# A change to a kernel

A Trainium2 kernel in Tile. Each change is traced through the code before it is run; then its result is given, and at the end why.

## The inputs

The reference program's inputs, by name, type and shape:

~~~text
r_token_idx: int32 [16384, 32]
r_mh1_idx: int32 [16384, 20]
r_mh2_idx: int32 [16384, 20]
r_mh3_idx: int32 [16384, 20]
r_oh1_idx: int32 [16384]
r_oh2_idx: int32 [16384]
r_oh3_idx: int32 [16384]
r_oh4_idx: int32 [16384]
L0_rec_word_emb: float32 [50000, 300]
L0_rec_emb_mh1: float32 [1000, 64]
L0_rec_emb_mh2: float32 [5000, 64]
L0_rec_emb_mh3: float32 [10000, 64]
L0_rec_emb_oh1: float32 [100, 64]
L0_rec_emb_oh2: float32 [50, 64]
L0_rec_emb_oh3: float32 [20, 64]
L0_rec_emb_oh4: float32 [1000, 64]
L0_rec_wide_mh1: float32 [1000, 1]
L0_rec_wide_mh2: float32 [5000, 1]
L0_rec_wide_mh3: float32 [10000, 1]
L0_rec_wide_oh1: float32 [100, 1]
L0_rec_wide_oh2: float32 [50, 1]
L0_rec_wide_oh3: float32 [20, 1]
L0_rec_wide_oh4: float32 [1000, 1]
L0_rec_W1: float32 [748, 1024]
L0_rec_b1: float32 [1024]
L0_rec_W2: float32 [1024, 512]
L0_rec_b2: float32 [512]
L0_rec_W3: float32 [512, 256]
L0_rec_b3: float32 [256]
L0_rec_Wd: float32 [256, 1]
L0_rec_bd: float32 [1]
~~~

## The kernel

This version passes the check below.

~~~python
from contextlib import ExitStack
import concourse.bass as bass
import concourse.tile as tile
from concourse import mybir
from concourse.masks import make_identity
from concourse._compat import with_exitstack
F32 = mybir.dt.float32
BF16 = mybir.dt.bfloat16
FP8 = mybir.dt.float8e3
I32 = mybir.dt.int32
U32 = mybir.dt.uint32
U16 = mybir.dt.uint16
U8 = mybir.dt.uint8
SIZES = {F32: 4, I32: 4, U32: 4, BF16: 2, U16: 2, FP8: 1, U8: 1}
AF = mybir.ActivationFunctionType
ALU = mybir.AluOpType
AX = mybir.AxisListType
P = 128
N_TOK, TOK_D = 32, 300
N_MH, EMB = 20, 64
ROW = EMB + 1
D1, D2, D3 = 1024, 512, 256
TOK_GROUP = 2
TOK_LAG = 3
TOK_BUFS = 6
HOT_BUFS = 2
LANES = 8
WAKE = 27
EARLY = 3
BLOCK = 256
LAYER_TILES = 3
TWOS, ONES = 12, 8
SLOTS = 2 * LAYER_TILES
FRONT_STEPS = 24
FRONT_PACE = 2.0
TILE_STEPS = 10.4
TILE_STEPS_SUMS = 8.5
TILE_STEPS_LAST = 9.0
STORE_LAG = 2
HALF = P // 2
UPPER = 256.0
COUNT = 64.0
N_SMALL = 3 * N_MH + 4
ONEHOT = 6
SPLIT = 7
PART = 3 * SPLIT
STEPS = -(-HALF // ONEHOT)
TABLE_PACE = 1.5
LAYER_TIME = 2.5
SMALL = ("e1", "o4", "e2", "e3", "o1", "o2", "o3")
WIDE_IN_FRONT = ("mh1", "mh3", "oh2", "oh4")
COLUMN = {f: k * ROW for k, f in enumerate(("e1", "e2", "e3", "o1", "o2", "o3", "o4"))}
TOK_AT = 7 * ROW
WIDE_AT = COLUMN["o4"]
G_COLS = TOK_AT + TOK_D
IDX_MH = N_TOK
IDX_COLS = N_TOK + N_SMALL
class Instruction:
    __slots__ = ("emit", "sequencer", "stream", "tick", "waits", "known", "signals", "value", "batch")
    def __init__(self, emit, sequencer, stream):
        self.emit, self.sequencer, self.stream = emit, sequencer, stream
        self.signals = False
        self.batch = [self]
    def knows(self, stream):
        return self.tick if stream == self.stream else self.known.get(stream, 0)
class Queue:
    def __init__(self, program, name, engine):
        self.program, self.name, self.engine = program, name, engine
    def __getattr__(self, method):
        def record(*args, **operands):
            aps = [x for x in args if isinstance(x, bass.AP)]
            named = {k: x for k, x in operands.items() if isinstance(x, bass.AP)}
            outs = [named.pop("out")] if "out" in named else [aps.pop(0)]
            call = getattr(self.engine, method)
            return self.program.record(
                lambda: call(*args, **operands), self.name, self.name, aps + list(named.values()), outs
            )
        return record
class Program:
    def __init__(self, tc):
        self.tc, self.nc = tc, tc.nc
        self.engines = {
            "PE": self.nc.tensor,
            "DVE": self.nc.vector,
            "ACT": self.nc.scalar,
            "POOL": self.nc.gpsimd,
            "SP": self.nc.sync,
        }
        self.tensor, self.vector, self.scalar, self.gpsimd = (
            Queue(self, name, self.engines[name]) for name in ("PE", "DVE", "ACT", "POOL")
        )
        self.streams, self.in_order, self.ticks, self.members = {}, [], [], []
        for name in ("PE", "DVE", "ACT", "POOL"):
            self.stream(name, True)
        self.known = {name: {} for name in self.engines}
        self.accesses, self.program = {}, []
        self.lanes = 0
        self.taken = {}
    def stream(self, name, in_order=False):
        if name not in self.streams:
            self.streams[name] = len(self.in_order)
            self.in_order.append(in_order)
            self.ticks.append(0)
            self.members.append([])
        return self.streams[name]
    @staticmethod
    def region(ap):
        size = SIZES[ap.dtype]
        pitch = size_of(ap.tensor)
        at = int(ap.offset) * size
        p0, b0 = divmod(at, pitch)
        dims = [(int(step), int(n)) for step, n in ap.ap]
        span = sum((n - 1) * abs(step) for step, n in dims[1:])
        return p0, p0 + dims[0][1], b0, b0 + (span + 1) * size
    def record(self, emit, sequencer, stream, reads, writes, clear=(), batch=None):
        ins = Instruction(emit, sequencer, self.stream(stream))
        if batch is not None:
            batch.append(ins)
            ins.batch = batch
        needed = {}
        def need(other):
            other = other.batch[-1]
            if other.batch is ins.batch:
                return
            if other.stream == ins.stream and stream == "PE":
                return
            best = needed.get(other.stream)
            if best is None or best.tick < other.tick:
                needed[other.stream] = other
        regions = [(self.region(ap), ap.tensor.name, False) for ap in reads if on_chip(ap)]
        regions += [(self.region(ap), ap.tensor.name, True) for ap in writes if on_chip(ap)]
        for (p0, p1, b0, b1), name, write in regions:
            for (q0, q1, c0, c1, wrote, _), other in self.accesses.get(name, {}).items():
                if (write or wrote) and p0 < q1 and q0 < p1 and b0 < c1 and c0 < b1:
                    need(other)
            if name in self.taken and not write and sequencer != "PE":
                banks, bank = self.taken.pop(name)
                banks.free.append(bank)
        for other in clear:
            need(other)
        known = self.known[sequencer]
        waits = [o for s, o in needed.items() if known.get(s, 0) < o.tick]
        waits = [
            o
            for o in waits
            if not any(d is not o and d.knows(o.stream) >= o.tick for d in waits)
        ]
        if waits:
            known = dict(known)
            for o in waits:
                for s, tick in o.known.items():
                    if known.get(s, 0) < tick:
                        known[s] = tick
                known[o.stream] = max(known.get(o.stream, 0), o.tick)
                o.signals = True
            self.known[sequencer] = known
        ins.waits = waits
        self.ticks[ins.stream] += 1
        ins.tick = self.ticks[ins.stream]
        ins.known = known
        self.members[ins.stream].append(ins)
        for region, name, write in regions:
            p0, p1, b0, b1 = region
            held = self.accesses.setdefault(name, {})
            if write:
                for key in [
                    k for k in held if p0 <= k[0] and k[1] <= p1 and b0 <= k[2] and k[3] <= b1
                ]:
                    if held[key] is not ins:
                        del held[key]
        for region, name, write in regions:
            self.accesses[name][(*region, write, ins.stream)] = ins
        self.program.append(ins)
        return ins
    def dma(self, queue, lane=None, **operands):
        name = "SP" if queue is self.nc.sync else "ACT"
        clear = ()
        if lane is None:
            lane = f"lane{self.lanes % LANES}"
            self.lanes += 1
            before = self.members[self.stream(lane)]
            clear = before[-1:]
        out, in_ = operands["out"], operands["in_"]
        return self.record(lambda: queue.dma_start(**operands), name, lane, [in_], [out], clear)
    def gather(self, lane, out, table, index, batch, buffer):
        def emit():
            return self.nc.gpsimd.indirect_dma_start(
                out=out,
                out_offset=None,
                in_=table,
                in_offset=bass.IndirectOffsetOnAxis(ap=index, axis=0),
            )
        return self.record(emit, "POOL", lane, [index], [out if batch else buffer], batch=batch)
    def emit(self, last):
        semaphores = {}
        counts = [0] * len(self.in_order)
        def semaphore(s):
            if s not in semaphores:
                name = next(n for n, k in self.streams.items() if k == s)
                semaphores[s] = self.tc.alloc_semaphore(f"sem_{name}")
            return semaphores[s]
        for s, ordered in enumerate(self.in_order):
            if any(not ordered or i.signals for i in self.members[s]):
                semaphore(s)
        def wait(engine, waits):
            for k in range(0, len(waits), 2):
                ins = engine.wait_ge(semaphore(waits[k].stream), waits[k].value)
                for o in waits[k + 1 : k + 2]:
                    ins.wait_op(semaphore(o.stream), o.value, "sem-ge")
        with self.tc.tile_critical():
            for ins in self.program:
                engine, waits = self.engines[ins.sequencer], ins.waits
                wait(engine, waits[1:])
                made = ins.emit()
                for o in waits[:1]:
                    made.wait_op(semaphore(o.stream), o.value, "sem-ge")
                s = ins.stream
                if not self.in_order[s]:
                    counts[s] += 16
                    made.then_inc(semaphore(s), 16)
                elif ins.signals:
                    counts[s] += 1
                    made.then_inc(semaphore(s), 1)
                ins.value = counts[s]
                assert counts[s] < 32768
            wait(self.engines["SP"], last)
def size_of(tensor):
    n = 1
    for d in list(tensor.shape)[1:]:
        n *= int(d)
    return n * SIZES[tensor.dtype]
def on_chip(ap):
    return ap.space in (bass.MemoryType.SB, bass.MemoryType.PSUM)
class Banks:
    def __init__(self, program, pool, shape, name, bufs):
        self.program = program
        self.free = [
            pool.tile(shape, F32, name=f"{name}{k}", tag=f"{name}{k}") for k in range(bufs)
        ]
    def next(self):
        if not self.free:
            self.flush()
        bank = self.free.pop(0)
        self.program.taken[bank.tensor.name] = (self, bank)
        return bank
class Ring:
    def __init__(self, pool, shape, dtype, name, bufs):
        self.all = [
            pool.tile(shape, dtype, name=f"{name}{k}", tag=f"{name}{k}") for k in range(bufs)
        ]
        self.used = 0
    def next(self):
        self.used += 1
        return self.all[(self.used - 1) % len(self.all)]
    @property
    def slot(self):
        return (self.used - 1) % len(self.all)
@with_exitstack
def kernel_body(
    ctx: ExitStack,
    tc: tile.TileContext,
    idx: bass.AP,
    word: bass.AP,
    mh1: bass.AP,
    mh2: bass.AP,
    mh3: bass.AP,
    oh1: bass.AP,
    oh2: bass.AP,
    oh3: bass.AP,
    oh4: bass.AP,
    w1: bass.AP,
    b1: bass.AP,
    w2: bass.AP,
    b2: bass.AP,
    w3: bass.AP,
    b3: bass.AP,
    wd: bass.AP,
    bd: bass.AP,
    out: bass.AP,
):
    nc = tc.nc
    B = out.shape[0]
    NSUB, N = BLOCK // P, LAYER_TILES * P
    M1, M2, M3 = D1 // P, D2 // P, D3 // P
    NK = 6
    tables = {"e1": mh1, "o4": oh4, "e2": mh2, "e3": mh3, "o1": oh1, "o2": oh2, "o3": oh3}
    slices, n_h = {}, 0
    for f in SMALL:
        n = -(-tables[f].shape[0] // P)
        slices[f] = (n_h, n_h + n)
        n_h += n
    program = Program(tc)
    core, nc = nc, program
    pool = ctx.enter_context(tc.tile_pool(name="sbuf", bufs=1))
    psum = ctx.enter_context(tc.tile_pool(name="psum", bufs=1, space=bass.MemoryType.PSUM))
    def tile_of(shape, dtype, name):
        return pool.tile(shape, dtype, name=name, tag=name)
    tokp = Ring(pool, [P, TOK_GROUP * TOK_D], F32, "tok_rows", TOK_BUFS)
    idxp = Ring(pool, [P, NSUB, N_TOK], I32, "it", 4)
    ix_tile = tile_of([P, 2, N_SMALL], I32, "ix")
    low_tile = tile_of([P, max(2 * N_SMALL, n_h)], I32, "low")
    keys_tile = tile_of([P, max(4 * N_SMALL, n_h)], BF16, "keys")
    scp = Ring(pool, [P, P, 2, 2], BF16, "sc", 2)
    ohp = Ring(pool, [P, 2 * ONEHOT, n_h], BF16, "hot", HOT_BUFS)
    cp = Ring(pool, [P, n_h, HALF], U16, "cnt", 2)
    gp = Ring(pool, [P, G_COLS], F32, "g", 3)
    wp = Ring(pool, [P, 1], F32, "wide", 2)
    x_ring = tile_of([P, SLOTS, NK, P], F32, "x")
    shared = {
        "even": tile_of([P, max(M2 * N, PART * ROW)], F32, "even"),
        "odd": tile_of([P, max(M1 * N, PART * ROW)], F32, "odd"),
    }
    ps_h = Banks(program, psum, [P, 512], "ph", 2)
    ps_c = Banks(program, psum, [P, 2, 512], "pc", 2)
    pg_tile = psum.tile([P, 512], F32, name="pg", tag="pg")
    own = psum.tile([P, 512], F32, name="own", tag="own")
    chunk_rows = [
        [(0, 300, 428)],
        [(0, 428, 556)],
        [(0, 556, 684)],
        [(1, 684, 748), (1 + EMB, 0, TOK_D - 2 * P)],
        [(0, TOK_D - 2 * P, TOK_D - P)],
        [(0, TOK_D - P, TOK_D)],
    ]
    chunk_k = [max(at + b - a for at, a, b in rows) for rows in chunk_rows]
    chunk_at = [1, 1 + 2 * ROW, 1 + 4 * ROW, WIDE_AT, G_COLS - 2 * P, G_COLS - P]
    N_EARLY = 3
    def sync_dma(**operands):
        return program.dma(core.sync, **operands)
    ident = tile_of([P, P], F32, "ident")
    make_identity(nc, ident)
    ident_bf = tile_of([P, P], BF16, "ident_bf")
    nc.vector.tensor_copy(ident_bf, ident)
    scale = tile_of([P, NK], F32, "scale")
    nc.vector.memset(scale, 1.0)
    nc.vector.memset(scale[:, 0:1], 1.0 / N_MH)
    nc.vector.memset(scale[0:EMB, 1:2], 1.0 / N_MH)
    nc.vector.memset(scale[:, 4:6], 1.0 / N_TOK)
    nc.vector.tensor_reduce(scale[:, 3:4], ident[:, 0 : 1 + EMB], AX.X, ALU.add)
    nc.vector.tensor_scalar(
        scale[:, 3:4], scale[:, 3:4], 1.0 - 1.0 / N_TOK, 1.0 / N_TOK, op0=ALU.mult, op1=ALU.add
    )
    tok_sum = own[:, 128 : 128 + TOK_D]
    iota_i = low_tile[:, 0:n_h]
    nc.gpsimd.iota(iota_i, pattern=[[1, n_h]], base=0, channel_multiplier=0)
    iota_s = keys_tile[:, 0:n_h]
    nc.vector.tensor_copy(iota_s, iota_i)
    nc.vector.tensor_copy(own[:, 0 : n_h // 2], iota_s.bitcast(F32))
    iota = own[:, 0 : n_h // 2].bitcast(BF16)
    first = tile_of([P, 1, N_SMALL], I32, "first")
    lookups = [("e1", N_MH), ("e2", N_MH), ("e3", N_MH), ("o1", 1), ("o2", 1), ("o3", 1), ("o4", 1)]
    at = 0
    for f, n in lookups:
        nc.vector.memset(first[:, :, at : at + n], slices[f][0])
        at += n
    terms = tile_of([P, n_h, 3 * ROW], BF16, "terms")
    early_use = gp.all[-1]
    minus_count = early_use[:, 0 : P // 2].bitcast(BF16)
    nc.vector.tensor_single_scalar(minus_count, ident, -1.0 / COUNT, op=ALU.mult)
    zeros = early_use[:, P // 2 : P // 2 + ROW]
    nc.vector.memset(zeros, 0.0)
    def load_tables(part0, tag):
        raw = shared[tag][:, 0 : PART * ROW].rearrange("p (h d) -> p h d", d=ROW)
        for f in SMALL:
            table, (h0, h1) = tables[f], slices[f]
            full, rest = divmod(table.shape[0], P)
            a, b = max(h0, part0), min(h0 + full, part0 + PART)
            if a < b:
                sync_dma(
                    out=raw[:, a - part0 : b - part0, :],
                    in_=table[(a - h0) * P : (b - h0) * P, :].rearrange("(h p) d -> p h d", p=P),
                )
            if rest and part0 <= h0 + full < part0 + PART:
                sync_dma(out=raw[rest:P, h0 + full - part0, :], in_=zeros[rest:P, :])
                sync_dma(out=raw[0:rest, h0 + full - part0, :], in_=table[full * P :, :])
        return raw
    def convert_tables():
        tags = ("even", "odd")
        parts = range(0, n_h, PART)
        raws = [load_tables(parts[k], tags[k]) for k in range(2)]
        yield
        pieces = []
        for k, part0 in enumerate(parts):
            for at in range(part0, min(part0 + PART, n_h), SPLIT):
                pieces.append((k, at, min(at + SPLIT, part0 + PART, n_h)))
        def term(p, c):
            _, a, b = pieces[p]
            return terms[:, a:b, c * ROW : (c + 1) * ROW]
        def rows(p):
            k, a, b = pieces[p]
            return raws[k][:, a - parts[k] : b - parts[k], :]
        def make(p, c):
            if c == 0:
                nc.scalar.activation(term(p, 0), rows(p), AF.Copy, scale=COUNT)
                return
            _, a, b = pieces[p]
            left = ps_h.next()[:, 0 : (b - a) * ROW].rearrange("p (h d) -> p h d", d=ROW)
            nc.tensor.matmul(left, ident, rows(p), start=True, stop=False)
            for k in range(c):
                nc.tensor.matmul(left, minus_count, term(p, k), start=False, stop=(k == c - 1))
            nc.scalar.activation(term(p, c), left, AF.Copy, scale=COUNT)
        for step in range(len(pieces) + 2):
            for c in (2, 1, 0):
                if 0 <= step - c < len(pieces):
                    make(step - c, c)
            k, _, b = pieces[min(max(step - 2, 0), len(pieces) - 1)]
            if step >= 2 and b in parts and k + 2 < len(parts):
                raws.append(load_tables(parts[k + 2], tags[k % 2]))
            yield 1
    w1_sb = tile_of([P, NK, D1], F32, "w1_sb")
    w2_sb = tile_of([P, M1, D2], F32, "w2_sb")
    w3_sb = tile_of([P, M2, D3], F32, "w3_sb")
    wd_sb = tile_of([P, M3], F32, "wd_sb")
    b1_sb = tile_of([P, M1], F32, "b1_sb")
    b2_sb = tile_of([P, M2], F32, "b2_sb")
    b3_sb = tile_of([P, M3], F32, "b3_sb")
    bd_sb = tile_of([1, 1], F32, "bd_sb")
    def load_weights():
        nc.vector.memset(w1_sb[0:1, 3, :], 0.0)
        for k, rows in enumerate(chunk_rows):
            for at, a, b in rows:
                sync_dma(out=w1_sb[at : at + b - a, k, :], in_=w1[a:b, :])
        sync_dma(out=w2_sb, in_=w2.rearrange("(k p) m -> p k m", p=P))
        sync_dma(out=w3_sb, in_=w3.rearrange("(k p) m -> p k m", p=P))
        for sb, dram in ((wd_sb, wd), (b1_sb, b1), (b2_sb, b2), (b3_sb, b3), (bd_sb, bd)):
            sync_dma(out=sb, in_=dram)
    g_of = {}
    def features(t):
        if t not in g_of:
            g_of[t] = gp.next()
        return g_of[t]
    tiles_all = B // P
    n_groups = N_TOK // TOK_GROUP
    n_all = B // P * n_groups + TOK_LAG
    summed = set()
    token_indices = {}
    def add_up(t, q, rows):
        a, b = rows
        if q == 0:
            nc.vector.tensor_add(tok_sum, a, b)
        else:
            nc.vector.tensor_add(tok_sum, tok_sum, a)
            to = tok_sum
            if q == n_groups - 1:
                to = features(t)[:, TOK_AT:G_COLS]
                summed.add(t)
            nc.vector.tensor_add(to, tok_sum, b)
    def tokens():
        under_way = []
        for n in range(n_all):
            if n < n_all - TOK_LAG:
                t, q = divmod(n, n_groups)
                it = token_indices[t // NSUB][:, t % NSUB, :].bitcast(U32)
                tok_rows, batch = tokp.next(), []
                rows = []
                for r in range(TOK_GROUP):
                    j = q * TOK_GROUP + r
                    rows.append(tok_rows[:, r * TOK_D : (r + 1) * TOK_D])
                    program.gather(f"gather{tokp.slot}", rows[-1], word, it[:, j : j + 1], batch, tok_rows)
                under_way.append((t, q, rows))
            if n >= TOK_LAG:
                add_up(*under_way.pop(0))
            yield 1
    def load_indices(blk):
        b0 = blk * BLOCK
        it = idxp.next()
        sync_dma(
            out=it, in_=idx[b0 : b0 + BLOCK, 0:N_TOK].rearrange("(s p) c -> p s c", p=P)
        )
        ix = ix_tile
        sync_dma(
            out=ix, in_=idx[b0 : b0 + BLOCK, IDX_MH:IDX_COLS].rearrange("(p f) c -> p f c", f=2)
        )
        token_indices[blk] = it
        return ix
    def lookup_keys(ix):
        low = low_tile[:, 0 : 2 * N_SMALL].rearrange("p (w c) -> p w c", w=2)
        nc.vector.tensor_single_scalar(low, ix, P - 1, op=ALU.bitwise_and)
        nc.vector.tensor_single_scalar(ix, ix, 7, op=ALU.logical_shift_right)
        keys = keys_tile[:, 0 : 4 * N_SMALL].rearrange("p (w c) -> p w c", w=2)
        view = keys.rearrange("p w (f c) -> p w f c", f=2)
        nc.vector.tensor_copy(view[:, 0], low)
        nc.vector.tensor_add(view[:, 1], ix, first.to_broadcast([P, 2, N_SMALL]))
        return keys
    def key_columns(keys):
        two = ps_c.next()
        pk = two[:, 0, 0:P].bitcast(BF16).rearrange("p (w c) -> p w c", w=2)
        for w in range(2):
            nc.tensor.transpose(pk[:, w, :], keys[:, w, :], ident_bf)
        sc = scp.next()
        def evict():
            nc.vector.tensor_copy(
                sc.rearrange("p c w d -> p w c d"), pk.unsqueeze(3).to_broadcast([P, 2, P, 2])
            )
        return sc, evict
    def one_hots(sc, s, i):
        b = i * ONEHOT
        rows = min(ONEHOT, HALF - b)
        hot = ohp.next()
        shape = [P, 2 * rows, n_h // 2, 2]
        at = s * HALF + b
        nc.vector.tensor_tensor(
            hot[:, 0 : 2 * rows, :].rearrange("p i (n d) -> p i n d", d=2),
            iota.rearrange("p (n d) -> p n d", d=2).unsqueeze(1).to_broadcast(shape),
            sc[:, at : at + rows].rearrange("p b w d -> p (b w) d").unsqueeze(2).to_broadcast(shape),
            ALU.is_equal,
        )
        upper = hot.rearrange("p (k w) n -> p k w n", w=2)[HALF:P, 0:rows, 0, 0:P]
        nc.scalar.activation(upper, upper, AF.Copy, scale=UPPER)
        return hot
    def counts(cnt, hot, i):
        b = i * ONEHOT
        rows = min(ONEHOT, HALF - b)
        n = rows // 2
        pc = ps_c.next()
        for k in range(rows):
            at = k % n * n_h
            nc.tensor.matmul(
                pc[:, k // n, at : at + n_h], hot[:, 2 * k, 0:P], hot[:, 2 * k + 1, :], start=True, stop=True
            )
        nc.scalar.activation(
            cnt[:, :, b : b + rows].rearrange("l h (g k) -> l h g k", g=2),
            pc[:, :, 0 : n * n_h].rearrange("l g (k h) -> l h g k", h=n_h),
            AF.Copy,
        )
    def field_columns(g, pair):
        a, b = COLUMN[pair[0]], COLUMN[pair[-1]]
        by_field = g[:, 0:TOK_AT].rearrange("p (f d) -> p f d", d=ROW)
        return by_field[:, a // ROW : b // ROW + 1 : max((b - a) // ROW, 1)]
    def small_sums(t, cnt):
        by_slice = cnt.bitcast(FP8)
        for i in (0, 2, 4, 6):
            pair = SMALL[i : i + 2]
            n = len(pair)
            pg = pg_tile[:, 0 : 2 * 3 * ROW].rearrange("p (f d) -> p f d", f=2)
            def evict(pair=pair, n=n, pg=pg):
                nc.vector.tensor_reduce(
                    field_columns(features(t), pair),
                    pg[:, 0:n, :].rearrange("p f (c d) -> p f d c", c=3),
                    AX.X,
                    ALU.add,
                )
            for j, f in enumerate(pair):
                h0, h1 = slices[f]
                for h in range(h0, h1):
                    nc.tensor.matmul(
                        pg[:, j, :], by_slice[:, h, :], terms[:, h, :], start=(h == h0), stop=(h == h1 - 1)
                    )
                    yield evict if f == pair[-1] and h == h1 - 1 else None
    def wide_term(g):
        wide = wp.next()
        nc.vector.tensor_reduce(
            wide,
            g[:, 2 * ROW - 1 : 8 * ROW - 1].rearrange("p (c d) -> p c d", d=2 * ROW)[:, :, 0:2],
            AX.XY,
            ALU.add,
        )
        nc.vector.tensor_add(g[:, WIDE_AT : WIDE_AT + 1], wide, g[:, 0:1])
    class Block:
        def __init__(self, first, n):
            self.first, self.n, self.missing = first, n * P, NK * n
            at = first % SLOTS
            self.x = x_ring[:, at : at + n]
        def transpose(self, t, ks):
            at = t - self.first
            g = features(t)
            n = 3
            banks = len(ks) // n
            if banks > 1:
                two = ps_c.next()
            else:
                two = ps_h.next()[:, 0 : n * P].unsqueeze(1)
            pt = two[:, :, 0 : n * P].rearrange("p a (c b) -> p a c b", c=n)
            for j, k in enumerate(ks):
                c = chunk_at[k]
                nc.tensor.transpose(pt[:, j // n, j % n, :], g[:, c : c + P], ident)
            self.missing -= len(ks)
            def evict():
                nc.vector.tensor_tensor(
                    self.x[:, at, ks[0] : ks[-1] + 1, :].rearrange("p (a c) b -> p a c b", a=banks),
                    pt,
                    scale[:, ks[0] : ks[-1] + 1]
                    .rearrange("p (a c) -> p a c", a=banks)
                    .unsqueeze(3)
                    .to_broadcast([P, banks, n, P]),
                    ALU.mult,
                )
            return evict
        def chunk(self, k):
            return self.x[: chunk_k[k], :, k, :]
        def wide(self):
            return self.x[0:1, :, 3, :]
    def early_part(block):
        part = []
        for pair in range(2):
            two = ps_c.next()
            part += [two[:, 0, :], two[:, 1, :]]
        part.append(pg_tile)
        for m, to in enumerate(part):
            for k in range(N_EARLY):
                nc.tensor.matmul(
                    to[:, 0 : block.n],
                    w1_sb[: chunk_k[k], k, m * P : (m + 1) * P],
                    block.chunk(k)[:, 0],
                    start=(k == 0),
                    stop=False,
                )
        return part
    pending, rows_out, stores = [], [], []
    def flush_rows():
        while rows_out:
            rows_out.pop(0)()
    def flush_stores(all_of_them=False):
        for entry in list(stores):
            entry[0] -= 1
            if all_of_them or entry[0] < 0:
                stores.remove(entry)
                entry[1]()
    def flush_outputs():
        while pending:
            pending.pop(0)()
    ps_h.flush = flush_outputs
    def N_of(src):
        return src.shape[-1] * (src.shape[1] if len(src.shape) == 3 else 1)
    def layer(dst, weights, bias, srcs, n_out, part=None):
        n = N_of(srcs[0])
        for m in range(n_out):
            if rows_out:
                if m:
                    flush_rows()
                else:
                    flush_outputs()
            begun = part is not None and m < len(part)
            ph = part[m] if begun else ps_h.next()
            for k, src in enumerate(srcs):
                if begun and k < N_EARLY:
                    continue
                if k == len(srcs) - 1:
                    flush_outputs()
                to = ph[:, 0:n]
                if len(src.shape) == 3:
                    to = to.rearrange("p (a b) -> p a b", b=P)
                nc.tensor.matmul(
                    to,
                    weights[: src.shape[0], k, m * P : (m + 1) * P],
                    src,
                    start=(k == 0),
                    stop=(k == len(srcs) - 1),
                )
                if k < len(srcs) - 1:
                    yield 1
            def evict(m=m, ph=ph):
                nc.scalar.activation(dst()[:, m, 0:n], ph[:, 0:n], AF.Relu, bias=bias[:, m : m + 1])
            pending.append(evict)
            yield 1
    def mlp(block, part=None):
        n = block.n
        hidden = {}
        def h(name, m, tag):
            def get():
                if name not in hidden:
                    hidden[name] = shared[tag][:, 0 : m * N].rearrange("p (m n) -> p m n", m=m)
                return hidden[name]
            return get
        h1, h2, h3 = h("h1", M1, "odd"), h("h2", M2, "even"), h("h3", M3, "odd")
        yield from layer(h1, w1_sb, b1_sb, [block.chunk(k) for k in range(NK)], M1, part)
        yield from layer(h2, w2_sb, b2_sb, [h1()[:, k, 0:n] for k in range(M1)], M2)
        flush_outputs()
        yield from layer(h3, w3_sb, b3_sb, [h2()[:, k, 0:n] for k in range(M2)], M3)
        def finish():
            po = ps_h.next()
            po = po[0:1, 0:n].rearrange("o (a b) -> o a b", b=P)
            y = block.wide()
            nc.tensor.matmul(po, ident[0:1, 0:1], y, start=True, stop=False)
            for k in range(M3):
                nc.tensor.matmul(
                    po,
                    wd_sb[:, k : k + 1],
                    h3()[:, k, 0:n].rearrange("p (a b) -> p a b", b=P),
                    start=False,
                    stop=(k == M3 - 1),
                )
            nc.scalar.activation(y, po, AF.Sigmoid, bias=bd_sb)
            b0 = block.first * P
            def store():
                sync_dma(out=out[b0 : b0 + n, :].rearrange("(a b) o -> o a b", b=P), in_=y)
            stores.append([STORE_LAG, store])
        rows_out.append(finish)
    class Paced:
        def __init__(self, gen, size=1):
            self.gen, self.size, self.done = gen, size, 0
        def to(self, size):
            while self.done < size:
                work = next(self.gen, self)
                if work is self:
                    return
                self.done += (work or 0) * self.size
        def finish(self):
            for _ in self.gen:
                pass
    n_of = {f: slices[f][1] - slices[f][0] for f in SMALL}
    sizes_of_pairs = [sum(n_of[f] for f in SMALL[i : i + 2]) for i in (0, 2, 4, 6)]
    large = -(-sizes_of_pairs[1] // 6)
    early_sums = {1: sizes_of_pairs[0], 9: sizes_of_pairs[2], **{i: large for i in range(3, 7)}}
    early_sums[7] = sizes_of_pairs[1] - 5 * large
    late_sums = {2: large, 10: sizes_of_pairs[3]}
    sums_done = [0]
    for i in range(STEPS):
        sums_done.append(min(sums_done[-1] + early_sums.get(i, 0) + late_sums.get(i, 0), n_h))
    later = []
    def run_sums(gen, n, step, due):
        for _ in range(n):
            evict = next(gen, None)
            if evict:
                later.append((due, evict))
    def flush(step):
        for entry in [e for e in later if e[0] <= step]:
            later.remove(entry)
            entry[1]()
    tiles = B // P
    n_steps = tiles * STEPS + WAKE
    mlp_work = NK * M1 + M1 * M2 + M2 * M3
    sizes = [LAYER_TILES] * ((tiles - 2 * TWOS - ONES) // LAYER_TILES) + [2] * TWOS + [1] * ONES
    ends = [n for k, size in enumerate(sizes) for n in [sum(sizes[: k + 1])] * size]
    block_of = {}
    front = FRONT_STEPS * FRONT_PACE
    pace = (n_all - front) / (n_steps - FRONT_STEPS)
    def tokens_by(step):
        return min(FRONT_PACE * step, front + pace * (step - FRONT_STEPS))
    def speed(step):
        left = n_steps - step
        return 1 / (TILE_STEPS if left > WAKE else TILE_STEPS_SUMS if left > STEPS + EARLY else TILE_STEPS_LAST)
    def start(block):
        layers = Paced(mlp(block), LAYER_TIME * block.n / P)
        layers.total = mlp_work * layers.size
        return layers
    def block_for(t):
        if t not in block_of:
            n = ends[t] - t
            block = Block(t, n)
            block_of.update({t + k: block for k in range(n)})
        return block_of[t]
    ix = load_indices(0)
    toks = Paced(tokens())
    tables_on_chip = convert_tables()
    next(tables_on_chip)
    tables_on_chip = Paced(tables_on_chip)
    sc, evict = key_columns(lookup_keys(ix))
    evict()
    hot = one_hots(sc, 0, 0)
    layers, cnt, sums, waiting, complete = None, None, None, [], []
    for step in range(n_steps):
        t, i = divmod(step, STEPS)
        s = t % NSUB
        blk = t // NSUB + 1
        more = blk * NSUB < tiles
        if i == 0:
            sums = small_sums(t - 1, cnt) if 1 <= t <= tiles else None
            if t < tiles:
                if s == 0 and t:
                    sc = next_sc
                cnt = cp.next()
        if t < tiles:
            hot_now = hot
            if more and s == 0 and i == 0:
                ix = load_indices(blk)
            if more and s == 0 and i == 8:
                next_keys = lookup_keys(ix)
            if i < STEPS - 1:
                hot = one_hots(sc, s, i + 1)
            elif t + 1 < tiles:
                hot = one_hots(next_sc if s == NSUB - 1 else sc, (s + 1) % NSUB, 0)
            flush_outputs()
            counts(cnt, hot_now, i)
            tables_on_chip.to(TABLE_PACE * (step - 2))
            if t == 1 and i == STEPS - 1:
                load_weights()
        else:
            flush_outputs()
        if sums:
            run_sums(sums, early_sums.get(i, 0), step, step)
        outputs = list(rows_out)
        if waiting and step >= waiting[0][0]:
            _, k, ks = waiting[0]
            if k in summed or ks[0] < N_EARLY and k == tiles - 1:
                waiting.pop(0)
                block = block_for(k)
                later.append((step, block.transpose(k, ks)))
                if not block.missing:
                    complete.append(block)
                    completed = step
        if complete and layers is None and step > completed:
            layers, target = start(complete.pop(0)), 0
        toks.to(tokens_by(step + 1))
        if t < tiles and more and s == 1 and i == (5 if t > 1 else 9):
            next_sc, evict = key_columns(next_keys)
            later.append((step, evict))
        ahead = 0
        if sums:
            ahead = n_h * (i + 1) / STEPS - sums_done[i + 1]
        if layers:
            target += mlp_work * LAYER_TIME * speed(step)
            layers.to(target + ahead)
            if layers.done >= layers.total:
                layers.finish()
                target -= layers.total
                layers = start(complete.pop(0)) if complete else None
        if sums:
            run_sums(sums, late_sums.get(i, 0), step, step + 1)
        flush(step)
        if outputs and rows_out[: len(outputs)] == outputs:
            flush_rows()
        flush_stores()
        if i == 0 and 2 <= t <= tiles + 1:
            wide_term(features(t - 2))
            if t - 2 < tiles - 1:
                waiting.append((step + 2, t - 2, range(NK)))
            else:
                waiting.append((step + 1, t - 2, range(N_EARLY)))
                waiting.append((step + 2, t - 2, range(N_EARLY, NK)))
        if step == n_steps - EARLY:
            part = early_part(block_of[tiles - 1])
    while complete or layers:
        if layers:
            layers.finish()
        layers = Paced(mlp(complete.pop(0))) if complete else None
    flush_outputs()
    flush_rows()
    for _, k, ks in waiting:
        block = block_for(k)
        block.transpose(k, ks)()
    Paced(mlp(block, part)).finish()
    flush_outputs()
    flush_rows()
    flush_stores(True)
    program.emit([program.members[program.stream(f"lane{k}")][-1] for k in range(LANES)])
def kernel(**inputs):
    import numpy as np
    import concourse.bacc as bacc
    from concourse.bass_utils import run_bass_kernel_spmd
    a = {k: np.asarray(v) for k, v in inputs.items()}
    def w(name):
        return a["L0_rec_" + name]
    batch = a["r_token_idx"].shape[0]
    indices = [a["r_token_idx"], a["r_mh1_idx"], a["r_mh2_idx"], a["r_mh3_idx"]]
    indices += [a[f"r_oh{i}_idx"][:, None] for i in (1, 2, 3, 4)]
    laid = {"idx": np.concatenate(indices, axis=1), "word_emb": w("word_emb")}
    for t in ("mh1", "mh2", "mh3", "oh1", "oh2", "oh3", "oh4"):
        row = [w("emb_" + t), w("wide_" + t)]
        laid[t] = np.concatenate(row[::-1] if t in WIDE_IN_FRONT else row, axis=1)
    for i in (1, 2, 3):
        laid[f"W{i}"] = w(f"W{i}")
        laid[f"b{i}"] = w(f"b{i}").reshape(-1, P).T
    laid["Wd"] = w("Wd").reshape(-1, P).T
    laid["bd"] = w("bd").reshape(1, 1)
    nc = bacc.Bacc("TRN2", target_bir_lowering=False, num_devices=1)
    arrays, args = {}, []
    for name, x in laid.items():
        x = np.ascontiguousarray(x)
        arrays[f"in_{name}_dram"] = x
        args.append(
            nc.dram_tensor(
                f"in_{name}_dram", x.shape, mybir.dt.from_np(x.dtype), kind="ExternalInput"
            ).ap()
        )
    args.append(nc.dram_tensor("out_0_dram", (batch, 1), F32, kind="ExternalOutput").ap())
    with tile.TileContext(nc) as tc:
        kernel_body(tc, *args)
    r = run_bass_kernel_spmd(nc, [arrays], core_ids=[0])
    return r.results[0]["out_0_dram"]
~~~

## The check

Each version is built for the chip and then run in the instruction-level simulator with its race detector on. The run must end, and the outputs must be finite and agree with the reference within bounds. A version can fail by a data race, a semaphore race, a deadlock, NaN or inf, wrong values, a read of memory that it has not written, or a refusal by the build. The simulator fills memory that was never written with NaN and refuses most reads of bytes that still belong to an earlier tile. Tile gives a tile its slot at its first write; tiles of one tag take their slots in the order in which the code first writes them, while other ready work may be reordered; a deadlock over slots is found when the kernel is built.

## Change 1, to the kernel above

~~~diff
--- before.py
+++ after.py
@@ -22,7 +22,7 @@
 D1, D2, D3 = 1024, 512, 256
 TOK_GROUP = 2
 TOK_LAG = 3
-TOK_BUFS = 6
+SUMS = 4
 HOT_BUFS = 2
 LANES = 8
 WAKE = 27
@@ -182,15 +182,17 @@
             clear = before[-1:]
         out, in_ = operands["out"], operands["in_"]
         return self.record(lambda: queue.dma_start(**operands), name, lane, [in_], [out], clear)
-    def gather(self, lane, out, table, index, batch, buffer):
+    def gather(self, lane, out, table, index, add):
         def emit():
+            how = dict(compute_op=ALU.add) if add else {}
             return self.nc.gpsimd.indirect_dma_start(
                 out=out,
                 out_offset=None,
                 in_=table,
                 in_offset=bass.IndirectOffsetOnAxis(ap=index, axis=0),
+                **how,
             )
-        return self.record(emit, "POOL", lane, [index], [out if batch else buffer], batch=batch)
+        return self.record(emit, "POOL", lane, [index], [out])
     def emit(self, last):
         semaphores = {}
         counts = [0] * len(self.in_order)
@@ -295,7 +297,7 @@
     psum = ctx.enter_context(tc.tile_pool(name="psum", bufs=1, space=bass.MemoryType.PSUM))
     def tile_of(shape, dtype, name):
         return pool.tile(shape, dtype, name=name, tag=name)
-    tokp = Ring(pool, [P, TOK_GROUP * TOK_D], F32, "tok_rows", TOK_BUFS)
+    tok_sums = [tile_of([P, SUMS, TOK_D], F32, f"tok_sums{k}") for k in range(2)]
     idxp = Ring(pool, [P, NSUB, N_TOK], I32, "it", 4)
     ix_tile = tile_of([P, 2, N_SMALL], I32, "ix")
     low_tile = tile_of([P, max(2 * N_SMALL, n_h)], I32, "low")
@@ -340,7 +342,6 @@
     nc.vector.tensor_scalar(
         scale[:, 3:4], scale[:, 3:4], 1.0 - 1.0 / N_TOK, 1.0 / N_TOK, op0=ALU.mult, op1=ALU.add
     )
-    tok_sum = own[:, 128 : 128 + TOK_D]
     iota_i = low_tile[:, 0:n_h]
     nc.gpsimd.iota(iota_i, pattern=[[1, n_h]], base=0, channel_multiplier=0)
     iota_s = keys_tile[:, 0:n_h]
@@ -434,32 +435,27 @@
     n_all = B // P * n_groups + TOK_LAG
     summed = set()
     token_indices = {}
-    def add_up(t, q, rows):
-        a, b = rows
-        if q == 0:
-            nc.vector.tensor_add(tok_sum, a, b)
-        else:
-            nc.vector.tensor_add(tok_sum, tok_sum, a)
-            to = tok_sum
-            if q == n_groups - 1:
-                to = features(t)[:, TOK_AT:G_COLS]
-                summed.add(t)
-            nc.vector.tensor_add(to, tok_sum, b)
+    def add_up(t):
+        nc.vector.tensor_reduce(
+            features(t)[:, TOK_AT:G_COLS],
+            tok_sums[t % 2].rearrange("p k d -> p d k"),
+            AX.X,
+            ALU.add,
+        )
+        summed.add(t)
     def tokens():
-        under_way = []
         for n in range(n_all):
+            t, q = divmod(n, n_groups)
             if n < n_all - TOK_LAG:
-                t, q = divmod(n, n_groups)
                 it = token_indices[t // NSUB][:, t % NSUB, :].bitcast(U32)
-                tok_rows, batch = tokp.next(), []
-                rows = []
-                for r in range(TOK_GROUP):
-                    j = q * TOK_GROUP + r
-                    rows.append(tok_rows[:, r * TOK_D : (r + 1) * TOK_D])
-                    program.gather(f"gather{tokp.slot}", rows[-1], word, it[:, j : j + 1], batch, tok_rows)
-                under_way.append((t, q, rows))
-            if n >= TOK_LAG:
-                add_up(*under_way.pop(0))
+                for j in range(q * TOK_GROUP, (q + 1) * TOK_GROUP):
+                    k = j % SUMS
+                    program.gather(
+                        f"sum{t % 2 * SUMS + k}", tok_sums[t % 2][:, k, :], word, it[:, j : j + 1], j >= SUMS
+                    )
+            t, q = divmod(n - TOK_LAG, n_groups)
+            if t >= 0 and q == n_groups - 1:
+                add_up(t)
             yield 1
     def load_indices(blk):
         b0 = blk * BLOCK
~~~

### Trace

**Step 1. The hunks in order.**
- Constants: `TOK_BUFS = 6` goes and `SUMS = 4` arrives.
- `Program.gather`: loses `batch` and `buffer`, gains `add`, which passes `compute_op=ALU.add`; it records a write of `[out]` and a read of `[index]`.
- Pool: ring `tok_rows0..5` ([P, 600] F32) goes; `tok_sums0`, `tok_sums1` ([P, 4, 300] F32) arrive.
- `tok_sum`, a view of PSUM tile `own`, columns 128 to 427, goes.
- `add_up` becomes one `tensor_reduce` from `tok_sums[t % 2]` into `features(t)[:, TOK_AT:G_COLS]`.
- `tokens`: streams `gather0..5` become `sum0..7`; token j goes to slot `j % 4`, accumulating when `j >= SUMS`.

**Step 2. Names and space.** `tokp`, `TOK_BUFS` and `tok_sum` have no remaining reader. `own` still carries `iota` in columns 0 to n_h//2, written in setup. SBUF per partition falls from 6 × 2400 = 14400 B to 2 × 4800 = 9600 B. Two more DMA streams mean two more semaphores: eight `lane` streams, eight `sum` streams and four engine streams, against the 256 on the core, of which some are reserved.

**Step 3. Shapes and regions.** `tok_sums[t % 2][:, k, :]` is [128, 300] with steps 1200 and 1. `region` uses pitch 4 × 300 × 4 = 4800 B, so slot 0 is bytes 0..1200, slot 1 is 1200..2400, slot 3 is 3600..4800. They are disjoint. The reduce input `"p k d -> p d k"` has free dims [1, 300] and [300, 4]; span is 299 + 900 = 1199, so the region is bytes 0..4800, the whole row. Reducing X leaves [128, 300], matching `TOK_AT:G_COLS` with `G_COLS = TOK_AT + TOK_D`. The partition step is one row, both operands are F32 in SBUF, and the engine is VectorE, which reduces along the free axis.

**Step 4. Who writes the bytes first?** Tile 0, n = 0: j = 0, 1 go to slots 0, 1 with `add` False. At n = 1, j = 2, 3 fill slots 2, 3, again plain. At n = 2, j = 4, 5 accumulate on slots 0, 1. Every accumulate therefore lands on a slot that a plain gather of the same tile wrote earlier. For tile 2, the same buffer restarts with plain writes at j = 0..3, so the sum of tile 0 does not leak in. Each slot gets 32 / 4 = 8 rows, and four slots make 32 tokens; `scale` still divides by `N_TOK`.

**Step 5. Can an accumulate start before the earlier gather has landed?** The Trainium skill's DMA page warns that an accumulate reads its destination and writes later, so another write landing in between is lost; the completion semaphore must be awaited. In `record`, j = 4 writes the region that j = 0 holds in `accesses`, both being writes, so `need(other)` is reached. The batch test does not return: with `batch=None` each instruction has its own list. The same-stream shortcut is `if other.stream == ins.stream and stream == "PE"`, which excludes `sum0`. `known.get(s, 0) < o.tick` holds because tick 1 of `sum0` has not been awaited. The wait is emitted as value 16 on `sem_sum0`, before Pool issues the DMA. Tick m waits for 16(m−1). The accumulate's read of its destination is not listed among the reads, but it covers the same bytes as the recorded write, so no dependency is lost.

**Step 6. The reduce, first trip.** Tile 0's reduce is recorded at n = 18, where n − 3 = 15 gives t = 0, q = 15. Could a lane's wait be dropped as implied by another? The last gathers are j = 28..31, tick 8 of `sum0..sum3`. Gather j = 31 on Pool knows tick 7 of the other lanes, and `d.knows(o.stream) >= o.tick` needs 8. No lane covers another, so all four waits at 128 survive, unless already known to DVE, which nothing supplies. At n = 16, 17, 18 the gathers of tile 1 have begun, on `sum4..sum7` and the other tile.

**Step 7. Reuse of a buffer.** Tile 2 starts at n = 32, after the reduce of tile 0 at n = 18 was recorded. Its j = 0 overlaps two held entries: the write of j = 28 and the full-row read by the reduce. The read's key spans bytes 0..4800, which a one-slot write does not contain, so it is not deleted and each of the four plain gathers finds it. The DVE wait implies tick 8 of `sum0`, because the reduce's `known` holds it; dropping the direct lane wait is sound. The middle trip t = 7 uses `sum4..7` the same way: its reduce is at n = 7·16+18 = 130 and tile 9 starts at n = 144.

**Step 8. Semaphore values.** Does a lane ever have two gathers in flight, so that partial counts could fill a threshold? Within a tile step 5 serialises them; across tiles step 7 does, through DVE. Each lane has at most one DMA outstanding. Per lane there are 8 gathers every two tiles, 64 counts per tile on average, against about 85 per tile on the old six lanes; `assert counts[s] < 32768` is thus further from its bound.

**Step 9. Index tiles.** `it` is read by gathers under distinct columns and streams, so the entries persist until `load_indices` rewrites the slot. `needed` keeps the highest tick per stream. Since lanes are serial, that tick covers the earlier ones.

**Step 10. Loop ends and waiting cycles.** For n = 0, 1, 2, n − 3 gives t = −1; n = 2 has q = 15, stopped by `t >= 0`. At the last n, n − 3 = 16·tiles − 1, so the final tile is reduced. `summed.add(t)` comes at the same n as before, as does the write into `features(t)`. All waits name earlier recorded instructions and every engine emits in that order, so no cycle can form. Pool stalls more, with two-token groups advancing only as older slots land, but this costs time only.

**Step 11. Legality of the accumulate.** The gather is issued from Pool. The Trainium skill's DMA page ties accumulation during DMA to SWDGE, and speaks of direct and indirect accumulates into SBUF. Source and destination are F32 with 300 elements a row, so there is no cast. Each destination row is named once; repeated indices repeat only sources. The signature of `indirect_dma_start` is not printed, so its acceptance of `compute_op` remains the open point.

**Step 12. Weighing.** The riskiest new access is the accumulate on a slot whose previous gather may still be in flight; `need(other)`, with its exception confined to `"PE"`, closes it. The next is overwriting a slot before its reduce, closed by the retained full-row read entry. The fp32 sum only changes order. The version is expected to pass, with residual doubt about the builder's acceptance of an accumulating gather.

Verdict before the run: it passes the check (chance of passing: 84 in 100).

### Result

The version passed the check. It also gave the right result on a Trainium2 chip.

## Why change 1 passed

A near version read memory that it had not written, or went out of bounds:

~~~text
RuntimeError: Attempt to read data for sbuf tensor tok_sums1_62 (id: 7) accessed memory that's uninitialized
~~~

From that version to this one:

~~~diff
--- before.py
+++ after.py
@@ -455,5 +455,5 @@
                     )
             t, q = divmod(n - TOK_LAG, n_groups)
-            if q == n_groups - 1:
+            if t >= 0 and q == n_groups - 1:
                 add_up(t)
             yield 1
~~~

The easiest place to break is the start of the loop in `tokens`. The reduce lags by `TOK_LAG` = 3 through `t, q = divmod(n - TOK_LAG, n_groups)`, with `n_groups` = 32 / 2 = 16. At n = 0, 1, 2 the dividend is -3, -2, -1, so Python gives t = -1 with q = 13, 14, 15.

At n = 2 a test on q alone is true. It calls `add_up(-1)`, which reads `tok_sums[t % 2]`; -1 % 2 is 1, so that is `tok_sums1`. By then only tile 0's gathers have been issued, into `tok_sums0`; the first write to `tok_sums1` is recorded at n = 16. The near version has that bare test, and its message names exactly this tensor, `tok_sums1_62`, as uninitialized. `if t >= 0 and q == n_groups - 1:` keeps out that call, so the first reduce is at n = 18, for tile 0.

The other risk is an accumulate issued while the slot's previous gather is in flight. The Trainium skill says nothing holds the bytes between an accumulate's read and write, so the earlier DMA's semaphore must be awaited. `record` supplies that wait: same-stream pairs are skipped only when `stream == "PE"`. The guard's rule comes from the code and the message.

The trace in hindsight. The forecast was right. Step 10 decided it: it finds t = −1 and q = 15 at n = 2 and closes it with `t >= 0`, though step 12 ranked the accumulate and the slot overwrite as the riskiest.

Step 5 is false in "Tick m waits for 16(m−1)". Tick 1 of `sum0` has no earlier gather on its lane. Tick 9, tile 2's j = 0, has no direct lane wait: tick 8 is reached through the reduce's wait, as step 7 says.

Step 11 left open whether `indirect_dma_start` accepts `compute_op`, whose signature is not printed. The pass settles that the builder accepts it, and the chip run gave the right result with it.

To carry over. When a lagged stage moves from a queue of started work to `divmod(n - TOK_LAG, n_groups)`, run the trips with n below the lag: Python's negative quotient has a remainder that can meet the end-of-tile test and select a buffer not yet written.
